# A change to a kernel

A Trainium2 kernel in raw Bass. Each change is traced through the code before it is run; then its result is given, and at the end why.

## The inputs

The reference program's inputs, by name, type and shape:

~~~text
x: float32 [1024, 512]
src: int32 [16384]
dst: int32 [16384]
edge_weight: float32 [16384]
L0_gnn_W: float32 [512, 512]
L0_gnn_bias: float32 [512]
L0_ffn_Wg: float32 [64, 512]
L0_ffn_bg: float32 [64]
L0_ffn_gamma: float32 [64, 512]
L0_ffn_beta: float32 [64, 512]
L0_ffn_W1: float32 [64, 512, 256]
L0_ffn_b1: float32 [64, 256]
L0_ffn_W3: float32 [64, 512, 256]
L0_ffn_b3: float32 [64, 256]
L0_ffn_W2: float32 [64, 256, 512]
L0_ffn_b2: float32 [64, 512]
L0_ffn_gs: float32 [512]
L0_ffn_bs: float32 [512]
L0_ffn_Ws1: float32 [512, 32]
L0_ffn_bs1: float32 [32]
L0_ffn_Ws3: float32 [512, 32]
L0_ffn_bs3: float32 [32]
L0_ffn_Ws2: float32 [32, 512]
L0_ffn_bs2: float32 [512]
~~~

## The kernel

This version passes the check below. Parts that the changes do not touch are left out, as marked.

~~~python
import numpy as np
import concourse.bass as bass
from concourse import mybir
from contextlib import ExitStack
N, D = 1024, 512
EDGES = 16384
EXPERTS, HID, HS = 64, 256, 32
EPS = 1e-5
P = 128
NB = N // P
DC = D // P
HC = HID // P
TILES = EDGES // P
WIN = 16
QUAD = 4
CAP = 80
ROUNDS = -(-N // CAP)
LIST = ROUNDS * CAP
# ... lines 19 to 24 stand in the diff
    f32, i32, u32 = mybir.dt.float32, mybir.dt.int32, mybir.dt.uint32
    ALU = mybir.AluOpType
    ACT = mybir.ActivationFunctionType
    AX = mybir.AxisListType.X
    ds = bass.ds
    ctx = ExitStack()
    with ctx:
        def sb(name, shape, dt=f32):
            return ctx.enter_context(nc.sbuf_tensor(name, shape, dt))
        def sem(name):
            return ctx.enter_context(nc.semaphore(name))
        nx_rows = nc.dram_tensor("nx_rows", (N, D), f32).ap()
        slots = nc.dram_tensor("slots", (EXPERTS * LIST, REC), f32).ap()
        y_rows = nc.dram_tensor("y_rows", (2 * N, D), f32).ap()
        w13 = sb("w13", [P, RING, 2, DC, HID])
        w2 = sb("w2", [P, RING, HC, D])
        X = sb("X", [P, NB, D])
        A = sb("A", [P, (N + WIN) * 8])
        HW = sb("HW", [P, NB, D])
        GW = sb("GW", [P, DC, D])
        osl = sb("osl", [P, 2, 8, P])
        M = sb("M", [P, 2, QUAD, P])
        xh = sb("xh", [P, 2, D])
        xhT = sb("xhT", [P, 2, DC, P])
        AT = sb("AT", [P, 2, NB, P])
        eT = sb("eT", [P, 3, P])
        wrow = sb("wrow", [1, 2 * P])
        wbase = wrow[:, P:2 * P].bitcast(i32)
        rounds_sb = sb("rounds_sb", [1, 2], i32)
        ident = sb("ident", [P, P])
        ones = sb("ones", [P, P])
        iota = sb("iota", [P, P])
        tokcol = sb("tokcol", [P, 1])
        eps_c = sb("eps_c", [P, 1])
        mhalf = sb("mhalf", [P, 1])
        stats = sb("stats", [P, 6 * NB])
# ... lines 61 to 65 left out
        R = sb("R", [P, DC, P])
        bc = sb("bc", [P, P])
        rowWg = sb("rowWg", [P, EXPERTS])
        gs4 = sb("gs4", [P, 2, DC])
        small = sb("small", [P, 256])
        raw_wg, raw_g, raw_b = AT[0:64, 0, 0:4, :], AT[0:64, 0, 4:8, :], AT[0:64, 1, 0:4, :]
        raw_b13 = AT[0:64, 1, 4:8, :]
        edge_src, edge_dst = xhT[:, 0, 0, :].bitcast(i32), xhT[:, 0, 1, :].bitcast(i32)
        edge_w = xhT[:, 0, 2, :]
        d8 = xhT[:, 0, 3, :].bitcast(i32)
        shi = xhT[:, 1, 0, :].bitcast(i32)
# ... lines 77 to 84 stand in the diff
        route_buf = osl[:, :, :, :].rearrange("p a b c -> p (a b c)")
        xt = route_buf[:, 0:512]
        nx = [route_buf[:, 512:1024], xh[:, 0, :]]
        tmp = route_buf[:, 1024:1536]
        nxT = [xhT[:, i, :, :] for i in range(2)]
# ... lines 90 to 116 stand in the diff
        mv2 = small[:, 16:32].rearrange("p (s a) -> p s a", a=2)
        ve1, r1, nm1 = small[:, 32:40], small[:, 40:48], small[:, 48:56]
        ve2, r2, nm2, s2 = small[:, 56:64], small[:, 64:72], small[:, 72:80], small[:, 80:88]
# ... lines 120 to 137 stand in the diff
        x_in = [sem(f"x_in{i}") for i in range(4)]
        late_in = sem("late_in")
        consts = sem("consts")
        sentinel_out = sem("sentinel_out")
        dve_chain = sem("dve_chain")
# ... lines 143 to 146 left out
        edges_ready = sem("edges_ready")
# ... lines 148 to 150 left out
        wsb_ready = sem("wsb_ready")
        sums_done = sem("sums_done")
        stats_ready = sem("stats_ready")
        std_ready = sem("std_ready")
        xh_ready = sem("xh_ready")
        xhT_ps = sem("xhT_ps")
# ... lines 157 to 163 stand in the diff
        a_chain = sem("a_chain")
        win_chain = sem("win_chain")
# ... lines 166 to 176 left out
        stack_ready, rank_ps, stackT_ready, rank_read = (sem(s) for s in (
            "stack_ready", "rank_ps", "stackT_ready", "rank_read"))
        z_ps, z_added = sem("z_ps"), sem("z_added")
        rec_ready = sem("rec_ready")
        rec_out = [sem(f"rec_out{i}") for i in range(2)]
        count_ready, count_ps = sem("count_ready"), sem("count_ps")
        tokens_ready = sem("tokens_ready")
        xg_clear = sem("xg_clear")
        w_in = [sem(f"w_in{i}") for i in range(RING)]
# ... lines 186 to 195 stand in the diff
        held = sem("held")
        def hold(engine):
            engine.sem_inc(held, 1)
# ... lines 199 to 202 left out
        @block.sync
        def _(sp):
# ... lines 205 to 214 stand in the diff
            sp.dma_start(raw_b13[:, 0:2, :], b1.rearrange(v3, c=HC)).then_inc(raw_in, 16)
            sp.dma_start(raw_b13[:, 2:4, :], b3.rearrange(v3, c=HC)).then_inc(raw_in, 16)
            sp.dma_start(gs4[:, 0, :], gs.rearrange("(p c) -> p c", c=DC)).then_inc(small_in, 16)
            sp.dma_start(gs4[:, 1, :], bs.rearrange("(p c) -> p c", c=DC)).then_inc(small_in, 16)
            sp.dma_start(bc[:, 0:64], bg.partition_broadcast(P)).then_inc(small_in, 16)
            sp.dma_start(bc[:, 64:96], bs1.partition_broadcast(P)).then_inc(small_in, 16)
# ... lines 221 to 226 stand in the diff
                sp.dma_start(w13[:, u, 0, :, :].rearrange("p c h -> p (c h)"), W1v[e]).then_inc(w_in[u], 16)
                sp.dma_start(w13[:, u, 1, :, :].rearrange("p c h -> p (c h)"), W3v[e]).then_inc(w_in[u], 16)
# ... lines 229 to 244 left out
            with sp.Fori(0, R2) as r:
# ... lines 246 to 253 left out
                with sp.If(r + 1 < R2):
                    for u in range(RING):
# ... lines 256 to 264 stand in the diff
            for s in range(NB):
                sp.wait_ge(fin_ready, s + 1)
                sp.dma_start(out[s * P:(s + 1) * P, :], X[:, s, :]).then_inc(out_done, 16)
            sp.wait_ge(out_done, 16 * NB)
        @block.gpsimd
        def _(pool):
# ... lines 271 to 273 left out
            g.affine_select(out=ident[:, :], in_=ones[:, :], pattern=[[-1, P]], compare_op=ALU.is_equal,
                            fill=0.0, base=0, channel_multiplier=1).then_inc(consts, 1)
            g.iota(iota[:, :], pattern=[[1, P]], base=0, channel_multiplier=0,
                   allow_small_or_imprecise_dtypes=True).then_inc(consts, 1)
            g.iota(tokcol[:, :], pattern=[[1, 1]], base=0, channel_multiplier=1,
# ... lines 279 to 299 stand in the diff
                ins.then_inc(pool_chain, 1)
                pool.wait_ge(pool_chain, pool_n[0])
            def scatter_records(s):
                pool.wait_ge(rec_ready, s + 1)
# ... lines 304 to 311 stand in the diff
            for s in range(NB + 2):
# ... lines 313 to 321 left out
                if s < NB:
                    pool.wait_ge(mv2_ready, s + 1)
                    link(g.tensor_scalar(ve2[:, c], mv2[:, s, 1:2], EPS, None, ALU.add))
                    link(g.tensor_tensor(r2[:, c], ve2[:, c], mhalf[:, :], ALU.pow))
                    link(g.tensor_tensor(s2[:, c], ve2[:, c], r2[:, c], ALU.mult))
# ... lines 327 to 335 stand in the diff
            R2 = pool.value_load(rounds_sb[0:1, 1:2], min_val=1, max_val=ROUNDS)
            def gather(col, b):
                g.indirect_dma_start(xg[b], None, nx_rows, bass.IndirectOffsetOnAxis(ap=idx_g[:, col:col + 1], axis=0),
                                     bounds_check=N - 1, oob_is_err=False).then_inc(xg_in[b], 16)
# ... lines 340 to 374 stand in the diff
                group(0, True, False)
# ... lines 376 to 383 stand in the diff
            a.memzero(A[:, :]).then_inc(a_chain, 1)
            act.wait_ge(raw_transposed, 1)
            a.copy(R[:, :, 0:64], bank[2][:, 0:256].rearrange("p (c e) -> p c e", c=DC)).then_inc(raw_evac, 1)
            a.copy(gT[:, :, :].rearrange("p c e -> p (c e)"), bank[2][:, 256:512]).then_inc(raw_evac, 1)
            act.wait_ge(raw_transposed, 2)
            a.copy(bT[:, :, :].rearrange("p c e -> p (c e)"), bank[3][:, 0:256]).then_inc(raw_evac, 1)
# ... lines 390 to 402 stand in the diff
            at_half(0)
# ... lines 404 to 427 left out
            with act.Fori(0, R2) as r:
                def group(g, first):
                    base = r * EXPERTS + g * RING
                    def silu(u):
                        act.wait_ge(h_ps, base + u + 1)
                        for m in range(HC):
                            ins = a.activation(sl[u % 2][:, m, :], bank[2 + u % 2][:, m * CAP:(m + 1) * CAP], ACT.Silu,
                                               bias=b13T[:, 0, m, ds(g * RING + u, 1)])
# ... lines 436 to 444 stand in the diff
                        if u:
# ... lines 446 to 452 left out
        def _(dve):
            v = nc.vector
            chain = [0]
            def link(ins):
# ... lines 457 to 473 stand in the diff
            link(v.tensor_copy(eT[:, :, :].rearrange("p a t -> p (a t)"), bank[0][:, 0:3 * P]))
            link(v.tensor_copy(wrow[:, :], bank[1][0:1, 0:2 * P]))
            link(v.tensor_reduce(rounds_sb[0:1, 0:1], wrow[:, P:2 * P], AX, ALU.max))
            v.tensor_copy(wbase, wrow[:, 0:P]).then_inc(edges_ready, 1)
# ... lines 478 to 500 stand in the diff
            R1 = dve.value_load(rounds_sb[0:1, 0:1], min_val=1, max_val=N // WIN)
            def sum_pair(r, j, with_x):
                if with_x:
                    for u in range(2):
                        b = j * 2 + u
                        v.tensor_scalar(xh[:, u, :], X[:, ds(b, 1), :].rearrange("p a n -> p (a n)"),
                                        mv[:, ds(b, 1), 0], rstd[:, ds(b, 1)],
# ... lines 508 to 531 stand in the diff
            with dve.If(more > 1):
                with dve.Fori(1, R1) as r:
                    w = dve.snap(r * 3)
                    v.tensor_scalar(eT[:, 0, :], eT[:, 0, :], float(P), None, ALU.subtract).then_inc(win_chain, 1)
                    v.tensor_scalar(wrow[:, 0:P], wrow[:, 0:P], float(P), None, ALU.add).then_inc(win_chain, 1)
                    dve.wait_ge(win_chain, w - 1)
                    v.tensor_scalar(wbase, wrow[:, 0:P], float(8 * N), None, ALU.min).then_inc(win_chain, 1)
                    dve.wait_ge(win_chain, w)
                    hold(dve)
                    with dve.Fori(0, NB // 2) as j:
# ... lines 542 to 550 stand in the diff
            def relu_add(s):
# ... lines 552 to 555 left out
                v.scalar_tensor_tensor(X[:, s, :], tmp, 0.0, X[:, s, :], ALU.max, ALU.add).then_inc(x1_ready, 1)
                dve.wait_ge(x1_ready, s + 1)
                link(v.bn_stats(st6, X[:, s, :]))
# ... lines 559 to 612 stand in the diff
                    relu_add(s)
                if 2 <= s < NB + 2:
                    rank(s - 2)
                    if s == NB + 1:
# ... lines 617 to 621 left out
                        v.tensor_copy(rounds_sb[0:1, 1:2], nround).then_inc(tokens_ready, 1)
                if s < NB:
                    dve.wait_ge(xt_ready, s + 1)
                    link(v.bn_stats(st6, xt))
                    v.bn_aggr(mv2[:, s, :], st6).then_inc(mv2_ready, 1)
            dve.wait_ge(tokens_ready, 1)
            R2 = dve.value_load(rounds_sb[0:1, 1:2], min_val=1, max_val=ROUNDS)
            with dve.Fori(0, R2) as r:
                dve.wait_ge(list_ps, r + 1)
                v.tensor_copy(TOK, bank[6][0:CAP, 0:64])
                v.tensor_copy(DROW, bank[6][0:CAP, 64:128])
                v.tensor_copy(CW, bank[6][0:CAP, 128:192]).then_inc(list_ready, 1)
                def rows(gi, u, count):
                    dve.wait_ge(xe_ps, count)
                    b = u % 2
                    for c in range(DC):
                        e = gi * RING + u
                        ins = v.tensor_scalar(xe[b][:, c, :], bank[b][:, c * CAP:(c + 1) * CAP], gT[:, c, ds(e, 1)],
                                              bT[:, c, ds(e, 1)], ALU.mult, ALU.add)
                    ins.then_inc(xe_ready, 1)
                rows(0, 0, r * EXPERTS + 1)
                def group(gi, last):
                    base = r * EXPERTS + gi * RING
                    for u in range(RING):
# ... lines 646 to 648 left out
                        for m in range(HC):
                            ins = v.scalar_tensor_tensor(hT[u % 2][:, m, :], bank[4 + u % 2][:, m * CAP:(m + 1) * CAP],
                                                         b13T[:, 1, m, ds(gi * RING + u, 1)], sl[u % 2][:, m, :],
                                                         ALU.add, ALU.mult)
                        ins.then_inc(hT_ready, 1)
# ... lines 654 to 661 stand in the diff
                v.tensor_tensor(X[:, s, :], X[:, s, :], yfin[:, s, 1, :], ALU.add).then_inc(fin_ready, 1)
        @block.tensor
        def _(pe):
# ... lines 665 to 682 left out
                ins = t.transpose(bank[3][:, 256 + 64 * c:320 + 64 * c], raw_b13[:, c, :], id64)
# ... lines 684 to 689 stand in the diff
                ins = t.matmul(bank[1][:, 320:384], ones[:, :], Wsb[:, c, :], start=(c == 0), stop=(c == DC - 1))
            ins.then_inc(sums_done, 1)
            pe.wait_ge(edges_ready, 1)
            R1 = pe.value_load(rounds_sb[0:1, 0:1], min_val=1, max_val=N // WIN)
            pe.wait_ge(gw_in, 16)
            def pair(r, j, with_x):
                half = pe.snap((r * (NB // 2) + j) * 4)
                quad = pe.snap(half * 2)
                for u in range(2):
                    if with_x:
                        pe.wait_ge(xh_ready, j * 2 + u + 1)
                        for c in range(DC):
                            ins = t.transpose(bank[4 + u][:, c * P:(c + 1) * P], xh[:, u, c:c + DC * (P - 1) + 1:DC], ident[:, :])
                        ins.then_inc(xhT_ps, 1)
# ... lines 704 to 709 stand in the diff
                                           M[:, q % 2, k, :], start=True, stop=True)
                        ins.then_inc(quad_done[q % 2], 1)
                    if with_x:
                        pe.wait_ge(xhT_ready, j * 2 + u + 1)
                        for c in range(DC):
                            ins = t.matmul(bank[6 + u][:, :], xhT[:, u, c, :], GW[:, c, :], start=(c == 0), stop=(c == DC - 1))
                        ins.then_inc(hw_ps, 1)
# ... lines 717 to 787 left out
            with pe.Fori(0, R2) as r:
                pe.wait_ge(list_in, (r + 1) * 16)
                hold(pe)
                for a in range(3):
# ... lines 792 to 805 stand in the diff
                        pe.wait_ge(xe_ready, base + u + 1)
# ... lines 807 to 812 left out
                    def down(u):
                        pe.wait_ge(hT_ready, base + u + 1)
                        for m in range(HC):
                            ins = t.matmul(bank[6 + u % 2][0:CAP, :], hT[u % 2][:, m, :], w2[:, u, m, :],
                                           start=(m == 0), stop=(m == HC - 1))
# ... lines 818 to 824 stand in the diff
                    down(RING - 1)
# ... lines 826 to 847 left out
~~~

## The check

Each version is built for the chip and then run in the instruction-level simulator with its race detector on. The run must end, and the outputs must be finite and agree with the reference within bounds. A version can fail by a data race, a semaphore race, a deadlock, NaN or inf, wrong values, a read of memory that it has not written, or a refusal by the build. The simulator fills memory that was never written with NaN and refuses most reads of bytes that still belong to an earlier tile.

## Change 1, to the kernel above

~~~diff
--- before.py
+++ after.py
@@ -19,6 +19,8 @@
 REC = 4
 RING = 8
 GROUPS = EXPERTS // RING
+XG, AHEAD = 8, 6
+YS = 4
 NOWHERE = 60000.0
 def moe_gnn(nc, x, src, dst, ew, W, bias, Wg, bg, gamma, beta, W1, b1, W3, b3, W2, b2,
             gs, bs, Ws1, bs1, Ws3, bs3, Ws2, bs2, out):
@@ -77,8 +79,8 @@
         slo = xhT[:, 1, 1, :].bitcast(i32)
         key = xhT[:, 1, 2, :]
         slof = xhT[:, 1, 3, :]
-        Ws = xh[:, 0, 0:4 * 64].rearrange("p (c n) -> p c n", c=DC)
-        Wsb = xh[:, 0, 4 * 64:8 * 64].rearrange("p (c n) -> p c n", c=DC)
+        Ws = HW[:, NB - 1, 0:4 * 64].rearrange("p (c n) -> p c n", c=DC)
+        Wsb = HW[:, NB - 1, 4 * 64:8 * 64].rearrange("p (c n) -> p c n", c=DC)
         sentinel = HW[:, 0:5, :].rearrange("p b d -> p (b d)")[:, 0:EXPERTS * LIST * REC // P]
         biasB = M[:, 0, :, :].rearrange("p a b -> p (a b)")
         stackB = M[0:97, 1, :, :].rearrange("p a b -> p (a b)")
@@ -90,27 +92,35 @@
         vr = route_buf[:, 1536:1664]
         er = route_buf[:, 1664:1760]
         sg = route_buf[:, 1760:1856]
-        oh = [[GW[:, 0, 128 * i + 64 * k:128 * i + 64 * k + 64] for k in range(2)] for i in range(2)]
+        oh = [GW[:, 0, 128 * i:128 * i + 128].rearrange("p (k e) -> p k e", k=2) for i in range(2)]
         Mk = [GW[:, 1, 64 * i:64 * i + 64] for i in range(2)]
         C = GW[:, 1, 128:192]
         tb = GW[:, 1, 192:256]
         junk = GW[:, 1, 256:320]
         hsig = GW[:, 1, 320:352]
+        slot = GW[:, 1, 352:352 + 2 * NB].bitcast(i32).rearrange("p (s k) -> p s k", k=2)
+        weighted = GW[:, 1, 384:448]
         stack = [GW[:, 2, 128 * i:128 * i + 97] for i in range(2)]
         before = GW[:, 0, 256:384]
         stackT = [GW[0:97, 3, 128 * i:128 * i + 128] for i in range(2)]
         late = A[:, :]
-        xg = [late[0:CAP, 512 * i:512 * i + 512] for i in range(2)]
-        xe = [late[:, 1024 + 320 * i:1344 + 320 * i].rearrange("p (c t) -> p c t", c=DC) for i in range(2)]
-        sl = [late[:, 1664 + 160 * i:1824 + 160 * i].rearrange("p (m t) -> p m t", m=HC) for i in range(2)]
-        hT = [late[:, 1984 + 160 * i:2144 + 160 * i].rearrange("p (m t) -> p m t", m=HC) for i in range(2)]
-        ysb = [late[0:CAP, 2304 + 512 * i:2816 + 512 * i] for i in range(2)]
-        L = late[0:EXPERTS, 3328:3328 + CAP * REC]
-        TOK = late[0:CAP, 3648:3648 + 64].bitcast(i32)
-        DROW = late[0:CAP, 3712:3712 + 64].bitcast(i32)
-        CW = late[0:CAP, 3776:3776 + 64]
-        idx_g = late[0:CAP, 3840:3840 + 10].bitcast(i32)
-        idx_s = late[0:CAP, 3856:3856 + 8].bitcast(i32)
+        xg = [late[0:CAP, 512 * i:512 * i + 512] for i in range(XG)]
+        o = 512 * XG
+        ysb = [late[0:CAP, o + 512 * i:o + 512 * i + 512] for i in range(YS)]
+        o += 512 * YS
+        xe = [late[:, o + 320 * i:o + 320 * i + 320].rearrange("p (c t) -> p c t", c=DC) for i in range(2)]
+        o += 640
+        sl = [late[:, o + 160 * i:o + 160 * i + 160].rearrange("p (m t) -> p m t", m=HC) for i in range(2)]
+        o += 320
+        hT = [late[:, o + 160 * i:o + 160 * i + 160].rearrange("p (m t) -> p m t", m=HC) for i in range(2)]
+        o += 320
+        L = late[0:EXPERTS, o:o + CAP * REC]
+        o += CAP * REC
+        TOK = late[0:CAP, o:o + 64].bitcast(i32)
+        DROW = late[0:CAP, o + 64:o + 128].bitcast(i32)
+        CW = late[0:CAP, o + 128:o + 192]
+        idx_g = late[0:CAP, o + 192:o + 192 + RING + AHEAD].bitcast(i32)
+        idx_s = late[0:CAP, o + 208:o + 208 + RING].bitcast(i32)
         yfin = w13[:, 0:4, :, :, :].rearrange("p r a c h -> p (r a c h)").rearrange(
             "p (s k d) -> p s k d", s=NB, k=2)
         mv1 = small[:, 0:16].rearrange("p (s a) -> p s a", a=2)
@@ -120,18 +130,18 @@
         m8, i8 = small[:, 88:96], small[:, 96:104].bitcast(u32)
         idf = [small[:, 104 + 2 * i:106 + 2 * i] for i in range(2)]
         ssum, rsum = small[:, 108:109], small[:, 109:110]
-        cw = [small[:, 110 + 2 * i:112 + 2 * i] for i in range(2)]
         pos = small[:, 114:116]
-        slot = [small[:, 116 + 2 * i:118 + 2 * i].bitcast(i32) for i in range(2)]
-        rec = [small[:, 120 + 8 * i:128 + 8 * i].rearrange("p (k a) -> p k a", k=2) for i in range(2)]
+        key8 = [small[:, 120 + 32 * i:128 + 32 * i] for i in range(2)]
+        w8 = [small[:, 128 + 32 * i:136 + 32 * i] for i in range(2)]
+        rec = small[:, 192:192 + NB * 2 * REC].rearrange("p (s k a) -> p s k a", k=2, a=REC)
         mn, mx, nwin = small[:, 136:137], small[:, 137:138], small[:, 138:139]
         spanf, spani = small[:, 139:140], small[:, 140:141].bitcast(i32)
         st6 = small[:, 142:148]
-        caps = small[0:1, 150:150 + ROUNDS]
-        over = small[0:1, 170:170 + ROUNDS]
-        most, nround = small[0:1, 185:186], small[0:1, 186:187]
-        stdv = small[:, 192:200]
-        lo8 = [small[:, 200 + 8 * i:208 + 8 * i] for i in range(2)]
+        rowz = GW[0:1, 0, 384:448]
+        caps = rowz[0:1, 0:ROUNDS]
+        over = rowz[0:1, 16:16 + ROUNDS]
+        most, nround = rowz[0:1, 32:33], rowz[0:1, 33:34]
+        stdv = ve2
         bank = [ctx.enter_context(nc.psum_tensor(f"bank{i}", [P, 512], f32)) for i in range(8)]
         edges_in, gw_in, raw_in, small_in, ws_in = (sem(s) for s in (
             "edges_in", "gw_in", "raw_in", "small_in", "ws_in"))
@@ -157,7 +167,7 @@
         xhT_ready = sem("xhT_ready")
         hw_ps = sem("hw_ps")
         hw_ready = sem("hw_ready")
-        lo_copied = sem("lo_copied")
+        key_copied, osl_chain, m_pool = sem("key_copied"), sem("osl_chain"), sem("m_pool")
         osl_ready = sem("osl_ready")
         m_ready = sem("m_ready")
         quad_done = [sem("first_quad_done"), sem("second_quad_done")]
@@ -186,10 +196,10 @@
         list_in, list_ps, list_ready = sem("list_in"), sem("list_ps"), sem("list_ready")
         list_tok = sem("list_tok")
         idx_copied = sem("idx_copied")
-        xg_in = [sem(f"xg_in{i}") for i in range(2)]
+        xg_in = [sem(f"xg_in{i}") for i in range(XG)]
         xe_ps, xe_ready, h_ps, sl_ready, hT_ready, y_ps, y_ready = (sem(s) for s in (
             "xe_ps", "xe_ready", "h_ps", "sl_ready", "hT_ready", "y_ps", "y_ready"))
-        y_out = [sem(f"y_out{i}") for i in range(2)]
+        y_out = [sem(f"y_out{i}") for i in range(YS)]
         fin_in = [sem(f"fin_in{i}") for i in range(NB)]
         fin_ready = sem("fin_ready")
         out_done = sem("out_done")
@@ -205,10 +215,6 @@
             edge_view = [a.rearrange("(t p) -> t p", p=P) for a in (dst, src, ew)]
             for to, a in zip((edge_dst, edge_src, edge_w), edge_view):
                 sp.dma_start(to, a).then_inc(edges_in, 16)
-            xv = x.rearrange("(b p) d -> p b d", p=P)
-            for i in range(4):
-                sp.dma_start(X[:, 2 * i:2 * i + 2, :], xv[:, 2 * i:2 * i + 2, :]).then_inc(x_in[i], 16)
-            sp.dma_start(GW[:, :, :], W.rearrange("(p c) n -> p c n", c=DC)).then_inc(gw_in, 16)
             v3 = "e (c d) -> e c d"
             for to, a in ((raw_wg, Wg), (raw_g, gamma), (raw_b, beta)):
                 sp.dma_start(to, a.rearrange(v3, c=4)).then_inc(raw_in, 16)
@@ -221,6 +227,10 @@
             sp.dma_start(bc[:, 96:128], bs3.partition_broadcast(P)).then_inc(small_in, 16)
             sp.dma_start(Ws[:, :, 0:32], Ws1.rearrange("(p c) n -> p c n", c=DC)).then_inc(ws_in, 16)
             sp.dma_start(Ws[:, :, 32:64], Ws3.rearrange("(p c) n -> p c n", c=DC)).then_inc(ws_in, 16)
+            xv = x.rearrange("(b p) d -> p b d", p=P)
+            for i in range(4):
+                sp.dma_start(X[:, 2 * i:2 * i + 2, :], xv[:, 2 * i:2 * i + 2, :]).then_inc(x_in[i], 16)
+            sp.dma_start(GW[:, :, :], W.rearrange("(p c) n -> p c n", c=DC)).then_inc(gw_in, 16)
             sp.wait_ge(consts, 6)
             sp.dma_start(slots.rearrange("(p n) r -> p (n r)", p=P), sentinel).then_inc(sentinel_out, 16)
             def load_expert(e, u):
@@ -256,9 +266,9 @@
                         used = sp.snap(r * EXPERTS + (EXPERTS - RING + u + 1))
                         sp.wait_ge(y_ps, used)
                         load_expert(u, u)
-            last = sp.snap(R2 * (16 * EXPERTS // 2))
+            last = sp.snap(R2 * (16 * EXPERTS // YS))
             yv = y_rows.rearrange("(k s p) d -> s p k d", k=2, p=P)
-            for i in range(2):
+            for i in range(YS):
                 sp.wait_ge(y_out[i], last)
             for s in range(NB):
                 sp.dma_start(yfin[:, s, :, :], yv[s]).then_inc(fin_in[s], 16)
@@ -279,21 +289,47 @@
                    allow_small_or_imprecise_dtypes=True).then_inc(consts, 1)
             g.memset(mhalf[:, :], -0.5).then_inc(consts, 1)
             g.memset(sentinel, NOWHERE).then_inc(consts, 1)
-            pool.wait_ge(consts, 6)
+            g.memset(rec, 0.0).then_inc(consts, 1)
+            pool.wait_ge(consts, 7)
+            g.iota(rec[:, :, :, 0], pattern=[[P, NB], [0, 2]], base=0, channel_multiplier=1,
+                   allow_small_or_imprecise_dtypes=True).then_inc(consts, 1)
+            g.iota(rec[:, :, :, 1], pattern=[[P, NB], [N, 2]], base=0, channel_multiplier=1,
+                   allow_small_or_imprecise_dtypes=True).then_inc(consts, 1)
+            pool.wait_ge(small_in, 80)
+            pool.wait_ge(ws_in, 32)
+            for c in range(DC):
+                g.tensor_scalar(R[:, c, 64:128], Ws[:, c, :], gs4[:, 0, c:c + 1], None, ALU.mult)
+                ins = g.tensor_scalar(Wsb[:, c, :], Ws[:, c, :], gs4[:, 1, c:c + 1], None, ALU.mult)
+            ins.then_inc(wsb_ready, 1)
             pool.wait_ge(edges_ready, 1)
             R1 = pool.value_load(rounds_sb[0:1, 0:1], min_val=1, max_val=N // WIN)
-            with pool.Fori(0, R1) as r:
-                with pool.Fori(0, NB // 2) as j:
-                    for h in range(4):
-                        at = (r * (NB // 2) + j) * 4 + h
-                        g.tensor_copy(lo8[h % 2], eT[:, 1, ds(j * 32 + 8 * h, 8)]).then_inc(lo_copied, 1)
-                        pool.wait_ge(lo_copied, at + 1)
+            def pair(r, j, first):
+                half = (r * (NB // 2) + j) * 4
+                for h in range(4):
+                    if not first or h >= 2:
+                        pool.wait_ge(m_pool, (half + (h - 1)) * 2)
                         hold(pool)
-                        for k in range(8):
-                            ins = g.tensor_scalar(osl[:, h % 2, k, :], iota[:, :], lo8[h % 2][:, k:k + 1], None, ALU.is_equal)
-                        ins.then_inc(osl_ready, 1)
-                        pool.wait_ge(a_chain, at * 8 + 1)
+                    g.tensor_copy(key8[h % 2], eT[:, 0, ds(j * 32 + 8 * h, 8)]).then_inc(key_copied, 1)
+                    g.tensor_copy(w8[h % 2], eT[:, 2, ds(j * 32 + 8 * h, 8)]).then_inc(key_copied, 1)
+                    pool.wait_ge(key_copied, (half + (h + 1)) * 2)
+                    for q in (2 * h, 2 * h + 1):
+                        if not first or q >= 2:
+                            pool.wait_ge(quad_done[q % 2], half + q // 2)
                         hold(pool)
+                        for k in range(QUAD - 1):
+                            t = (q % 2) * QUAD + k
+                            ins = g.tensor_scalar(M[:, q % 2, k, :], iota[:, :], key8[h % 2][:, t:t + 1], w8[h % 2][:, t:t + 1],
+                                                  ALU.is_equal, ALU.mult)
+                        ins.then_inc(m_pool, 1)
+            pair(0, 0, True)
+            with pool.Fori(1, NB // 2) as j:
+                pair(0, j, False)
+            with pool.If(R1 > 1):
+                with pool.Fori(1, R1) as r:
+                    pool.wait_ge(win_chain, r * 3)
+                    hold(pool)
+                    with pool.Fori(0, NB // 2) as j:
+                        pair(r, j, False)
             pool_n = [0]
             def link(ins):
                 pool_n[0] += 1
@@ -304,8 +340,8 @@
                 if s == 0:
                     pool.wait_ge(sentinel_out, 16)
                 for k in range(2):
-                    g.indirect_dma_start(slots, bass.IndirectOffsetOnAxis(ap=slot[s % 2][:, k:k + 1], axis=0),
-                                         rec[s % 2][:, k, :], None).then_inc(rec_out[s % 2], 16)
+                    g.indirect_dma_start(slots, bass.IndirectOffsetOnAxis(ap=slot[:, s, k:k + 1], axis=0),
+                                         rec[:, s, k, :], None).then_inc(rec_out[s % 2], 16)
             pool.wait_ge(edges_ready, 3)
             link(g.affine_select(out=before, in_=ones[:, :], pattern=[[1, P]], compare_op=ALU.is_gt,
                                  fill=0.0, base=0, channel_multiplier=-1))
@@ -327,9 +363,8 @@
                     link(g.tensor_tensor(nm2[:, c], mv2[:, s, 0:1], r2[:, c], ALU.mult))
                     g.tensor_scalar(nm2[:, c], nm2[:, c], -1.0, None, ALU.mult).then_inc(r2_ready, 1)
             pool.wait_ge(at_ps, 2 * NB)
-            g.memset(xg[0], 0.0).then_inc(xg_clear, 1)
-            g.memset(xg[1], 0.0).then_inc(xg_clear, 1)
-            pool.wait_ge(xg_clear, 2)
+            g.memset(late[0:CAP, 0:512 * XG], 0.0).then_inc(xg_clear, 1)
+            pool.wait_ge(xg_clear, 1)
             pool.wait_ge(nx_out[0], 16 * NB // 2)
             pool.wait_ge(nx_out[1], 16 * NB // 2)
             pool.wait_ge(tokens_ready, 1)
@@ -340,35 +375,36 @@
             def scatter(u, count):
                 pool.wait_ge(y_ready, count)
                 hold(pool)
-                g.indirect_dma_start(y_rows, bass.IndirectOffsetOnAxis(ap=idx_s[:, u:u + 1], axis=0), ysb[u % 2], None,
-                                     bounds_check=2 * N - 1, oob_is_err=False).then_inc(y_out[u % 2], 16)
+                g.indirect_dma_start(y_rows, bass.IndirectOffsetOnAxis(ap=idx_s[:, u:u + 1], axis=0), ysb[u % YS], None,
+                                     bounds_check=2 * N - 1, oob_is_err=False).then_inc(y_out[u % YS], 16)
             with pool.Fori(0, R2) as r:
                 pool.wait_ge(list_ready, r + 1)
                 hold(pool)
-                g.tensor_copy(idx_g[:, 0:2], TOK[:, 0:2]).then_inc(idx_copied, 1)
+                g.tensor_copy(idx_g[:, 0:AHEAD], TOK[:, 0:AHEAD]).then_inc(idx_copied, 1)
                 pool.wait_ge(idx_copied, r * (2 * GROUPS + 1) + 1)
                 hold(pool)
-                gather(0, 0)
-                gather(1, 1)
+                for u in range(AHEAD):
+                    gather(u, u)
                 def group(gi, first, last):
-                    n = RING if last else RING + 2
+                    n = RING if last else RING + AHEAD
                     base = r * EXPERTS + gi * RING
-                    pool.wait_ge(xg_in[0], (r * (EXPERTS // 2) + gi * (RING // 2) + 1) * 16)
-                    pool.wait_ge(xg_in[1], (r * (EXPERTS // 2) + gi * (RING // 2) + 1) * 16)
+                    for b in range(AHEAD):
+                        pool.wait_ge(xg_in[b], (r * GROUPS + gi + 1) * 16)
                     hold(pool)
                     g.tensor_copy(idx_g[:, 0:n], TOK[:, ds(gi * RING, n)]).then_inc(idx_copied, 1)
                     if not first:
-                        pool.wait_ge(y_out[0], (r * (EXPERTS // 2) + gi * (RING // 2)) * 16)
-                        pool.wait_ge(y_out[1], (r * (EXPERTS // 2) + gi * (RING // 2)) * 16)
+                        for b in range(YS):
+                            pool.wait_ge(y_out[b], (r * (EXPERTS // YS) + gi * (RING // YS)) * 16)
                         hold(pool)
                     g.tensor_copy(idx_s[:, :], DROW[:, ds(gi * RING, RING)]).then_inc(idx_copied, 1)
                     pool.wait_ge(idx_copied, r * (2 * GROUPS + 1) + gi * 2 + 3)
                     hold(pool)
                     for u in range(RING):
-                        if not (last and u >= RING - 2):
-                            pool.wait_ge(xe_ps, base + u + 1)
-                            hold(pool)
-                            gather(u + 2, u % 2)
+                        if not (last and u >= RING - AHEAD):
+                            if not first or u + AHEAD >= XG:
+                                pool.wait_ge(xe_ps, base + (u + AHEAD - XG + 1))
+                                hold(pool)
+                            gather(u + AHEAD, (u + AHEAD) % XG)
                         if u:
                             scatter(u - 1, base + u)
                     scatter(RING - 1, base + RING)
@@ -376,8 +412,8 @@
                 with pool.Fori(1, GROUPS - 1) as gi:
                     group(gi, False, False)
                 group(GROUPS - 1, False, True)
-                for i in range(2):
-                    pool.wait_ge(y_out[i], (r + 1) * (16 * EXPERTS // 2))
+                for b in range(YS):
+                    pool.wait_ge(y_out[b], (r + 1) * (16 * EXPERTS // YS))
         @block.scalar
         def _(act):
             a = nc.scalar
@@ -390,13 +426,44 @@
             a.copy(b13T[:, :, :, :].rearrange("p a m e -> p (a m e)"), bank[3][:, 256:512]).then_inc(raw_evac, 1)
             act.wait_ge(stats_ready, 1)
             a.activation(stdv, mv[:, :, 1], ACT.Sqrt, bias=eps_c[:, :]).then_inc(std_ready, 1)
+            act.wait_ge(edges_ready, 1)
+            R1 = act.value_load(rounds_sb[0:1, 0:1], min_val=1, max_val=N // WIN)
             act.wait_ge(sentinel_out, 16)
-            with act.Fori(0, NB // 2) as j:
-                for u in range(2):
-                    act.wait_ge(xhT_ps, j * 2 + u + 1)
-                    a.copy(xhT[:, u, :, :].rearrange("p c n -> p (c n)"), bank[4 + u][:, :]).then_inc(xhT_ready, 1)
-                    act.wait_ge(hw_ps, j * 2 + u + 1)
-                    a.copy(HW[:, ds(j * 2 + u, 1), :].rearrange("p a n -> p (a n)"), bank[6 + u][:, :]).then_inc(hw_ready, 1)
+            act.wait_ge(sums_done, 1)
+            def one_hots(half, j, h, first):
+                if not first or h >= 2:
+                    act.wait_ge(quad_done[1], half + (h - 1))
+                for k in range(8):
+                    ins = a.activation(osl[:, h % 2, k, :], iota[:, :], ACT.Abs, bias=eT[:, 1, ds(j * 32 + 8 * h + k, 1)])
+                ins.then_inc(osl_chain, 1)
+                act.wait_ge(osl_chain, half + (h + 1))
+                a.activation(osl[:, h % 2, :, :], osl[:, h % 2, :, :], ACT.Relu, scale=-1.0, bias=1.0).then_inc(osl_ready, 1)
+            def x_transposed(g, u):
+                act.wait_ge(xhT_ps, g + 1)
+                a.copy(xhT[:, u, :, :].rearrange("p c n -> p (c n)"), bank[4 + u][:, :]).then_inc(xhT_ready, 1)
+            def x_times_w(g, u):
+                act.wait_ge(hw_ps, g + 1)
+                a.copy(HW[:, ds(g, 1), :].rearrange("p a n -> p (a n)"), bank[6 + u][:, :]).then_inc(hw_ready, 1)
+            def pair(j, first):
+                half = j * 4
+                one_hots(half, j, 0, first)
+                if not first:
+                    x_times_w(j * 2 - 1, 1)
+                x_transposed(j * 2, 0)
+                one_hots(half, j, 1, first)
+                one_hots(half, j, 2, first)
+                x_times_w(j * 2, 0)
+                x_transposed(j * 2 + 1, 1)
+                one_hots(half, j, 3, first)
+            pair(0, True)
+            with act.Fori(1, NB // 2) as j:
+                pair(j, False)
+            x_times_w(NB - 1, 1)
+            with act.If(R1 > 1):
+                with act.Fori(1, R1) as r:
+                    with act.Fori(0, NB // 2) as j:
+                        for h in range(4):
+                            one_hots((r * (NB // 2) + j) * 4, j, h, False)
             def at_half(s):
                 act.wait_ge(at_ps, 2 * s + 1)
                 a.copy(AT[:, s % 2, 0:4, :].rearrange("p k n -> p (k n)"), bank[2 * (s % 2)][:, :]).then_inc(at_act, 1)
@@ -436,9 +503,9 @@
                         ins.then_inc(sl_ready, 1)
                     def result(u):
                         act.wait_ge(y_ps, base + u + 1)
-                        if not first or u >= 2:
-                            act.wait_ge(y_out[u % 2], (r * (EXPERTS // 2) + g * (RING // 2) + u // 2) * 16)
-                        a.activation(ysb[u % 2], bank[6 + u % 2][0:CAP, :], ACT.Copy,
+                        if not first or u >= YS:
+                            act.wait_ge(y_out[u % YS], (r * (EXPERTS // YS) + g * (RING // YS) + u // YS) * 16)
+                        a.activation(ysb[u % YS], bank[6 + u % 2][0:CAP, :], ACT.Copy,
                                      scale=CW[:, ds(g * RING + u, 1)]).then_inc(y_ready, 1)
                     for u in range(RING):
                         silu(u)
@@ -457,17 +524,28 @@
                 chain[0] += 1
                 ins.then_inc(dve_chain, 1)
                 dve.wait_ge(dve_chain, chain[0])
+            def mark(ins):
+                chain[0] += 1
+                ins.then_inc(dve_chain, 1)
+                return chain[0]
+            def need(*marks):
+                dve.wait_ge(dve_chain, max(marks))
             link(v.memset(eps_c[:, :], EPS))
             dve.wait_ge(edges_in, 48)
-            link(v.tensor_scalar(d8, edge_dst, 3, None, ALU.arith_shift_left))
-            link(v.tensor_scalar(shi, edge_src, 7, None, ALU.arith_shift_right))
-            link(v.tensor_scalar(slo, edge_src, P - 1, None, ALU.bitwise_and))
-            link(v.tensor_tensor(key, d8, shi, ALU.add))
-            link(v.tensor_copy(slof, slo))
-            link(v.tensor_reduce(mn, d8, AX, ALU.min))
-            link(v.tensor_reduce(mx, d8, AX, ALU.max))
-            link(v.tensor_scalar(key, key, mn, None, ALU.subtract))
-            link(v.tensor_tensor(spani, mx, mn, ALU.subtract))
+            c_d8 = mark(v.tensor_scalar(d8, edge_dst, 3, None, ALU.arith_shift_left))
+            c_hi = mark(v.tensor_scalar(shi, edge_src, 7, None, ALU.arith_shift_right))
+            c_lo = mark(v.tensor_scalar(slo, edge_src, P - 1, None, ALU.bitwise_and))
+            need(c_d8)
+            mark(v.tensor_reduce(mn, d8, AX, ALU.min))
+            c_mx = mark(v.tensor_reduce(mx, d8, AX, ALU.max))
+            need(c_hi)
+            c_key = mark(v.tensor_tensor(key, d8, shi, ALU.add))
+            need(c_lo, c_mx)
+            mark(v.tensor_scalar(slof, slo, -1.0, None, ALU.mult))
+            c_sp = mark(v.tensor_tensor(spani, mx, mn, ALU.subtract))
+            need(c_key)
+            mark(v.tensor_scalar(key, key, mn, None, ALU.subtract))
+            need(c_sp)
             link(v.tensor_scalar(spani, spani, 7, None, ALU.arith_shift_right))
             v.tensor_scalar(nwin, spani, 1.0, None, ALU.add).then_inc(edge_prepped, 1)
             dve.wait_ge(edges_transposed, 1)
@@ -478,23 +556,11 @@
             for b in range(NB):
                 if b % 2 == 0:
                     dve.wait_ge(x_in[b // 2], 16)
-                link(v.bn_stats(stats[:, 6 * b:6 * b + 6], X[:, b, :]))
+                c_st = mark(v.bn_stats(stats[:, 6 * b:6 * b + 6], X[:, b, :]))
+            need(c_st)
+            for b in range(NB):
                 ins = v.bn_aggr(mv[:, b, :], stats[:, 6 * b:6 * b + 6])
-                if b < NB - 1:
-                    link(ins)
-                else:
-                    ins.then_inc(stats_ready, 1)
-            dve.wait_ge(small_in, 80)
-            dve.wait_ge(ws_in, 32)
-            for c in range(DC):
-                link(v.tensor_scalar(R[:, c, 64:128], Ws[:, c, :], gs4[:, 0, c:c + 1], None, ALU.mult))
-                ins = v.tensor_scalar(Wsb[:, c, :], Ws[:, c, :], gs4[:, 1, c:c + 1], None, ALU.mult)
-                if c < DC - 1:
-                    link(ins)
-            ins.then_inc(wsb_ready, 1)
-            dve.wait_ge(sums_done, 1)
-            link(v.tensor_copy(rowWg[:, :], bank[1][:, 256:320]))
-            link(v.tensor_tensor(bc[:, 64:128], bc[:, 64:128], bank[1][:, 320:384], ALU.add))
+            ins.then_inc(stats_ready, 1)
             dve.wait_ge(std_ready, 1)
             link(v.reciprocal(rstd[:, :], stdv))
             dve.wait_ge(edges_ready, 1)
@@ -508,24 +574,25 @@
                                         ALU.subtract, ALU.mult).then_inc(xh_ready, 1)
                 done = dve.snap((r * (NB // 2) + j) * 4)
                 added = dve.snap(done * (2 * QUAD))
-                def sums(q):
-                    dve.wait_ge(quad_done[q % 2], done + (q // 2 + 1))
+                def bases(q):
                     _, at = nc.values_load_multi_w_load_instructions(
                         wbase[0:1, ds(j * 32 + QUAD * q, QUAD)], engines=[mybir.EngineType.DVE],
                         min_val=0, max_val=8 * N, skip_runtime_bounds_check_because="DVE bounded them by min and the keys are >= 0")
+                    return at
+                def sums(q, at):
+                    dve.wait_ge(quad_done[q % 2], done + (q // 2 + 1))
                     for k in range(QUAD):
                         to = A[:, ds(at[k], P)]
                         dve.wait_ge(a_chain, added + (QUAD * q + k + 1))
                         v.tensor_tensor(to, to, bank[2 + q % 2][:, k * P:(k + 1) * P], ALU.add).then_inc(a_chain, 1)
                 for q in range(8):
-                    for k in range(QUAD):
-                        t = j * 32 + QUAD * q + k
-                        ins = v.tensor_scalar(M[:, q % 2, k, :], iota[:, :], eT[:, 0, ds(t, 1)], eT[:, 2, ds(t, 1)],
-                                              ALU.is_equal, ALU.mult)
-                    ins.then_inc(m_ready, 1)
+                    t, k = j * 32 + (QUAD * q + QUAD - 1), QUAD - 1
+                    v.tensor_scalar(M[:, q % 2, k, :], iota[:, :], eT[:, 0, ds(t, 1)], eT[:, 2, ds(t, 1)],
+                                    ALU.is_equal, ALU.mult).then_inc(m_ready, 1)
                     if q:
-                        sums(q - 1)
-                sums(7)
+                        sums(q - 1, at)
+                    at = bases(q)
+                sums(7, at)
             with dve.Fori(0, NB // 2) as j:
                 sum_pair(0, j, True)
             more = dve.snap(R1)
@@ -542,9 +609,14 @@
                         sum_pair(r, j, False)
             dve.wait_ge(a_chain, R1 * TILES + 1)
             dve.wait_ge(hw_ps, NB)
+            dve.wait_ge(sums_done, 1)
+            link(v.tensor_copy(rowWg[:, :], bank[1][:, 256:320]))
+            link(v.tensor_tensor(bc[:, 64:128], bc[:, 64:128], bank[1][:, 320:384], ALU.add))
             v.memset(C, 0.0).then_inc(edges_ready, 1)
             dve.wait_ge(edges_ready, 2)
-            v.memset(junk, 0.0).then_inc(edges_ready, 1)
+            for i in range(2):
+                ins = v.memset(stack[i][:, 96:97], 1.0)
+            ins.then_inc(edges_ready, 1)
             def at_half(s):
                 dve.wait_ge(at_ps, 2 * s + 2)
                 v.tensor_copy(AT[:, s % 2, 4:8, :].rearrange("p k n -> p (k n)"), bank[2 * (s % 2) + 1][:, :]).then_inc(at_dve, 1)
@@ -559,54 +631,58 @@
                 v.bn_aggr(mv1[:, s, :], st6).then_inc(mv1_ready, 1)
             def route(t):
                 i = t % 2
+                cw = rec[:, t, :, 2]
                 dve.wait_ge(route_ps, t + 1)
-                link(v.scalar_tensor_tensor(tb, rowWg[:, :], mv2[:, t, 0:1], bc[:, 0:64], ALU.mult, ALU.add))
+                c_tb = mark(v.scalar_tensor_tensor(tb, rowWg[:, :], mv2[:, t, 0:1], bc[:, 0:64], ALU.mult, ALU.add))
+                mark(v.tensor_tensor(vr[:, 64:128], bank[7][:, 64:128], bc[:, 64:128], ALU.add))
+                need(c_tb)
                 link(v.scalar_tensor_tensor(vr[:, 0:64], bank[7][:, 0:64], s2[:, t:t + 1], tb, ALU.mult, ALU.add))
-                link(v.tensor_tensor(vr[:, 64:128], bank[7][:, 64:128], bc[:, 64:128], ALU.add))
                 v.tensor_scalar(er, vr[:, 0:96], -87.0, None, ALU.max).then_inc(vr_ready, 1)
+                if t >= 1:
+                    add_shared(t - 1)
                 dve.wait_ge(er_ready, t + 1)
                 link(v.tensor_scalar(er, er, 1.0, None, ALU.add))
                 link(v.reciprocal(sg, er))
-                link(v.max(m8, sg[:, 0:64]))
-                link(v.max_index(i8, m8, sg[:, 0:64]))
-                link(v.tensor_copy(idf[i], i8[:, 0:2]))
-                link(v.tensor_tensor(ssum, m8[:, 0:1], m8[:, 1:2], ALU.add))
-                link(v.reciprocal(rsum, ssum))
-                link(v.tensor_scalar(cw[i], m8[:, 0:2], rsum, None, ALU.mult))
-                for k in range(2):
-                    link(v.tensor_scalar(oh[i][k], iota[:, 0:64], idf[i][:, k:k + 1], None, ALU.is_equal))
-                link(v.tensor_scalar(tb, oh[i][0], cw[i][:, 0:1], None, ALU.mult))
-                link(v.scalar_tensor_tensor(stack[i][:, 0:64], oh[i][1], cw[i][:, 1:2], tb, ALU.mult, ALU.add))
-                link(v.tensor_tensor(Mk[i], oh[i][0], oh[i][1], ALU.add))
-                link(v.tensor_tensor(hsig, vr[:, 64:96], sg[:, 64:96], ALU.mult))
-                link(v.tensor_tensor(stack[i][:, 64:96], hsig, vr[:, 96:128], ALU.mult))
-                v.memset(stack[i][:, 96:97], 1.0).then_inc(stack_ready, 1)
+                c_m8 = mark(v.max(m8, sg[:, 0:64]))
+                c_hs = mark(v.tensor_tensor(hsig, vr[:, 64:96], sg[:, 64:96], ALU.mult))
+                need(c_m8)
+                c_i8 = mark(v.max_index(i8, m8, sg[:, 0:64]))
+                c_ss = mark(v.tensor_tensor(ssum, m8[:, 0:1], m8[:, 1:2], ALU.add))
+                need(c_hs, c_i8)
+                c_id = mark(v.tensor_copy(idf[i], i8[:, 0:2]))
+                mark(v.tensor_tensor(stack[i][:, 64:96], hsig, vr[:, 96:128], ALU.mult))
+                need(c_ss, c_id)
+                c_rs = mark(v.reciprocal(rsum, ssum))
+                c_oh = mark(v.tensor_tensor(oh[i], iota[:, 0:64].unsqueeze(1).broadcast_to([P, 2, 64]),
+                                            idf[i].unsqueeze(2).broadcast_to([P, 2, 64]), ALU.is_equal))
+                need(c_rs)
+                c_cw = mark(v.tensor_scalar(cw, m8[:, 0:2], rsum, None, ALU.mult))
+                need(c_oh)
+                mark(v.tensor_tensor(Mk[i], oh[i][:, 0, :], oh[i][:, 1, :], ALU.add))
+                need(c_cw)
+                link(v.tensor_scalar(weighted, oh[i][:, 0, :], rec[:, t, 0, 2:3], None, ALU.mult))
+                v.scalar_tensor_tensor(stack[i][:, 0:64], oh[i][:, 1, :], rec[:, t, 1, 2:3], weighted,
+                                       ALU.mult, ALU.add).then_inc(stack_ready, 1)
             def rank(t):
                 i = t % 2
                 dve.wait_ge(rank_ps, t + 1)
                 v.tensor_copy(stackT[i], bank[7][0:97, 0:P]).then_inc(stackT_ready, 1)
                 for k in range(2):
-                    link(v.tensor_tensor_reduce(out=junk, in0=oh[i][k], in1=bank[7][:, 128:192], scale=1.0, scalar=0.0,
-                                                op0=ALU.mult, op1=ALU.add, accum_out=pos[:, k:k + 1]))
-                if t >= 2:
-                    dve.wait_ge(rec_out[i], 32 * (t // 2))
-                link(v.scalar_tensor_tensor(slot[i], idf[i], float(LIST), pos, ALU.mult, ALU.add))
-                for k in range(2):
-                    link(v.tensor_scalar(rec[i][:, k, 0:1], tokcol[:, :], float(P * t), None, ALU.add))
-                    link(v.tensor_scalar(rec[i][:, k, 1:2], tokcol[:, :], float(P * t + N * k), None, ALU.add))
-                    link(v.tensor_copy(rec[i][:, k, 2:3], cw[i][:, k:k + 1]))
-                    link(v.memset(rec[i][:, k, 3:4], 0.0))
-                v.tensor_tensor(C, C, Mk[i], ALU.add).then_inc(rec_ready, 1)
-                dve.wait_ge(rec_ready, t + 1)
+                    c_pos = mark(v.tensor_tensor_reduce(out=junk if k else tb, in0=oh[i][:, k, :], in1=bank[7][:, 128:192],
+                                                        scale=1.0, scalar=0.0, op0=ALU.mult, op1=ALU.add,
+                                                        accum_out=pos[:, k:k + 1]))
+                mark(v.tensor_tensor(C, C, Mk[i], ALU.add))
+                need(c_pos)
+                v.scalar_tensor_tensor(slot[:, t, :], idf[i], float(LIST), pos, ALU.mult, ALU.add).then_inc(rec_ready, 1)
+            def add_shared(t):
+                dve.wait_ge(z_ps, t + 1)
+                v.tensor_tensor(X[:, t, :], X[:, t, :], bank[6][:, :], ALU.add).then_inc(z_added, 1)
             at_half(0)
             for s in range(NB + 3):
                 if s + 1 < NB:
                     if s >= 1:
                         dve.wait_ge(out_ps, s)
                     at_half(s + 1)
-                if s >= 3:
-                    dve.wait_ge(z_ps, s - 2)
-                    v.tensor_tensor(X[:, s - 3, :], X[:, s - 3, :], bank[6][:, :], ALU.add).then_inc(z_added, 1)
                 if 2 <= s < NB + 2:
                     route(s - 2)
                 if s < NB:
@@ -654,8 +730,8 @@
                 with dve.Fori(0, GROUPS - 1) as gi:
                     group(gi, False)
                 group(GROUPS - 1, True)
-                for i in range(2):
-                    dve.wait_ge(y_out[i], (r + 1) * (16 * EXPERTS // 2))
+                for i in range(YS):
+                    dve.wait_ge(y_out[i], (r + 1) * (16 * EXPERTS // YS))
             for s in range(NB):
                 dve.wait_ge(fin_in[s], 16)
                 link(v.tensor_tensor(X[:, s, :], X[:, s, :], yfin[:, s, 0, :], ALU.add))
@@ -684,6 +760,7 @@
             ins.then_inc(raw_transposed, 1)
             pe.wait_ge(raw_evac, 4)
             pe.wait_ge(wsb_ready, 1)
+            pe.wait_ge(edges_ready, 1)
             for c in range(DC):
                 t.matmul(bank[1][:, 256:320], ones[:, :], R[:, c, 0:64], start=(c == 0), stop=(c == DC - 1))
             for c in range(DC):
@@ -704,6 +781,7 @@
                     for q in range(4 * u, 4 * u + 4):
                         if q % 2 == 0:
                             pe.wait_ge(osl_ready, half + (q // 2 + 1))
+                        pe.wait_ge(m_pool, quad + (q + 1))
                         pe.wait_ge(m_ready, quad + (q + 1))
                         for k in range(QUAD):
                             ins = t.matmul(bank[2 + q % 2][:, k * P:(k + 1) * P], osl[:, (q // 2) % 2, (q % 2) * QUAD + k, :],
@@ -792,14 +870,14 @@
                     ins = t.transpose(bank[6][0:CAP, 64 * a:64 * a + 64], L[:, a:a + REC * (CAP - 1) + 1:REC], ident[0:64, 0:64])
                 ins.then_inc(list_ps, 1)
                 def rows(u, count):
-                    pe.wait_ge(xg_in[u % 2], count * 16)
+                    pe.wait_ge(xg_in[u % XG], count * 16)
                     for c in range(DC):
-                        ins = t.transpose(bank[u % 2][:, c * CAP:(c + 1) * CAP], xg[u % 2][:, c:c + DC * (P - 1) + 1:DC], ident[0:CAP, 0:CAP])
+                        ins = t.transpose(bank[u % 2][:, c * CAP:(c + 1) * CAP], xg[u % XG][:, c:c + DC * (P - 1) + 1:DC], ident[0:CAP, 0:CAP])
                     ins.then_inc(xe_ps, 1)
-                rows(0, r * (EXPERTS // 2) + 1)
+                rows(0, r * GROUPS + 1)
                 def group(gi, last):
                     base = r * EXPERTS + gi * RING
-                    pairs = r * (EXPERTS // 2) + gi * (RING // 2)
+                    turn = r * GROUPS + gi
                     uses = (r * GROUPS + gi + 1) * 48
                     def up(u):
                         pe.wait_ge(w_in[u], uses)
@@ -818,7 +896,7 @@
                         ins.then_inc(y_ps, 1)
                     for u in range(RING):
                         if not (last and u == RING - 1):
-                            rows(u + 1, pairs + ((u + 1) // 2 + 1))
+                            rows(u + 1, turn + ((u + 1) // XG + 1))
                         up(u)
                         if u:
                             down(u - 1)
~~~

### Trace

1. Hunks in order.
- Constants XG=8, AHEAD=6, YS=4.
- `Ws`, `Wsb` move from xh to `HW[:, NB-1, 0:512]`.
- `oh` becomes one [P,2,64] view; `slot`, `weighted` enter GW row 1; the late A layout grows.
- small: `cw`, `lo8` go; `key8`, `w8` enter and `rec` moves to 192:256; `caps`, `over`, `most`, `nround` go to `GW[0:1,0,384:448]`; `stdv = ve2`.
- Semaphores: `lo_copied` becomes `key_copied`, `osl_chain`, `m_pool`; xg_in has 8, y_out has 4.
- SP: the x and W loads go later; `last` is divided by YS.
- Pool: rec iotas, R and Wsb, three of each four M tiles.
- ACT: osl by Abs then Relu, interleaved with the xhT and HW copies.
- DVE: mark/need, split bases/sums, route/rank reordered, z add moved.
- PE: waits on edges_ready and m_pool; ring of 8 for xg.

2. Late layout. xg 0:4096, ysb 4096:6144, xe to 6784, sl to 7104, hT to 7424, L to 7744, TOK 7744, DROW 7808, CW 7872 to 7936, idx_g 7936:7950, idx_s 7952:7960. A has (1024+16)*8 = 8320 columns. ROUNDS=13 and LIST=1040. All fits, and idx_g needs RING+AHEAD=14. The last middle group gi=6 copies TOK 48:62, below 64.

3. small overlaps. mv1 0:16, mv2 16:32, ve1..s2 32:88, m8 88:96, i8 96:104, idf 104:108, ssum/rsum 108:110, pos 114:116. key8: 120:128 and 152:160. w8: 128:136 and 160:168. mn.. 136:141, st6 142:148. rec 192:192+64=256. The old caps at 150 and over at 170 moved, so key8[1] does not meet them. stdv=ve2 56:64: ACT writes it, DVE's reciprocal reads it before the sums; Pool writes ve2 only after mv2_ready from DVE, in the later stage. Ordered.

4. GW row 1: 352:368 slot, 384:448 weighted, junk 256:320, hsig 320:352. Row 0: oh 0:256, before 256:384, rowz 384:448. GW holds W until the last hw matmul. DVE waits `hw_ps, NB` before writing `C`; Pool writes `before` after `edges_ready, 3`. The increments are one early, one from C, one from the stack memsets, so order holds. The `ins.then_inc` stands only on the second stack memset, but both columns are DVE-written in order on a FIFO engine.

5. `Ws` in `HW[:,7,:]`: sentinel spans 64*1040*4/128 = 2080 columns, rows 0 to 4.06, so `HW[:, 0:5]`; row 7 is free. HW row 7 is written by ACT's x_times_w(7,1) after hw_ps 8. Readers of Wsb are PE's sums matmuls, with sums_done waited by ACT before pairs. Readers of Ws are Pool, before wsb_ready. Closed.

6. Pool's R writes: `a.copy(R[:, :, 0:64]` by ACT touches other columns. Pool waits small_in 80: gs, bs, bg, bs1, bs3 are five DMAs, 80. ws_in 32 is two. Pool's last `ins` increments wsb_ready; eight ops precede in one engine, each core on its own partitions with completion in order. PE waits for it. The four R multiplies lack their own increments, but Pool finishes them in order before the last.

7. New PE wait `edges_ready, 1` before the sums: bank[1] 256:384 against DVE's read `bank[1][0:1, 0:2*P]`, same bank. DVE increments edges_ready after that read, so no conflict. Does a cycle arise? DVE reaches edges_ready through edges_transposed, which PE does earlier by the passing order; it no longer waits sums_done until after the sums. `a.activation(stdv...)` waits stats_ready; DVE computes stats after edges_ready. PE: edges_ready, sums. ACT: stats, edges, sentinel_out, sums_done. Sentinel needs SP consts 6. The read of bank[1] at 256:384 by DVE now comes after the sums; is bank[1] rewritten in between? pair uses banks 2..7 only: bank[2+q%2], bank[4+u], bank[6+u]. After the pairs, the at transposes write `bank[2*(s%2)+1]`, so bank[1] for s=0. Does PE wait for DVE's rowWg reads before that? Those PE lines, 717 to 787, are left out.

8. DVE reads bank[1] after `hw_ps, NB` and a_chain; PE's first at transposes need A complete. A is complete at a_chain R1*128+1, incremented by DVE before rowWg. If PE waits only a_chain, its writes to `bank[1]` for s=0 race with DVE's `rowWg` read. PE also needs `HW` ready (hw_ready) for later matmuls, but transposes of A need only a_chain. In the before code, rowWg was read ahead of the sums, so no guard against it was needed. A candidate guard: edges_ready ≥ 2 or 3, incremented after the two links. The semaphore is named edges_ready and its count of 3 is waited by Pool before it writes `before`. Whether PE waits `edges_ready, 3` before the at transposes is unseen in the left-out lines, which are unchanged by the diff.

9. consts. Sentinel memset is the sixth increment or fewer: ones, ident, iota, tokcol, mhalf, sentinel make six. SP waits `consts, 6`. SP's wait of 6 is met when sentinel is written; Pool's own wait becomes 7 for the rec memset, which precedes the two rec iotas. Closed.

10. The window pass. Pool's key8 for h waits `m_pool ≥ (half+h-1)*2`, the last use of that slot (half h-2). M slot q waits `quad_done[q%2] ≥ half + q//2`, matching use q-2. ACT's osl for h waits `quad_done[1] ≥ half+h-1`. For half=0: h=2 needs 1 and h=3 needs 2; PE reaches both with osl_ready 2, so there is no cycle. `key_copied` rises by two per half: (half+h+1)*2. For r=1, Pool waits win_chain 3, which DVE makes after sums(7) of round 0.

11. ACT interleave. PE overwrites bank[6] at pair j after xhT_ready 2j+1, and x_times_w(2j-2) and x_transposed(2j-1) stand earlier on ACT. Bank[7]: x_times_w(2j-1) precedes x_transposed(2j). xhT[:,u] is rewritten only after hw_ps of its last reader. The one-hot is 1-|iota-lo| clipped at zero, with slof negated to match. Closed.

12. Expert loop. xg slot (u+6)%8: u=2 of the first group refills slot 0 after xe_ps base+1; rows(7+1) is group-internal, u/8=0, giving turn+1. Each slot gets 8 gathers per round, r*GROUPS+gi+1. ysb: EXPERTS/YS = 16 per slot per round, in agreement with `last`. Closed.

13. The shared-expert add. Before, the loop `for s in range(NB + 3)` did the add at s=3..10 for X[:,0]..X[:,7], z_added reaching 8. After, the add is `if t >= 1: add_shared(t - 1)` inside route(t), called only under `if 2 <= s < NB + 2`. At s=2, t=0: none. At s=3, t=1: add_shared(0). At s=9, t=7: add_shared(6). At s=10 the route and rank branches are skipped and nothing is added. Is add_shared(7) called elsewhere? The hunk is whole, lines 617 to 621 are untouched and cannot hold a name that is new, and no later hunk names it. So X[:,7,:] never receives its shared part and z_added stops at 7.

14. Who waits on z_added 8? Those lines are left out. What they must hold follows from the passing code: DVE read bank[6] for tile 7 at s=10, after tokens_ready (s=9), and PE's list transposes write `bank[6][0:CAP, ...]` in the expert loop. Between that read and DVE's `list_ps` wait the only DVE increment printed is z_added. A kernel free of races must therefore order the transposes by z_added reaching NB. With 7 as the final count that wait never ends, and DVE waits list_ps behind it. Should the wait be absent, tokens 896 to 1023 come out wrong instead.

15. Weighing. The dropped add_shared(7) is certain on every schedule. It leads first to a stall on z_added before the expert loop, and failing that to wrong values in the last token block. The bank[1] question of step 8 is only possible. Forecast: a hang, with wrong values the runner-up.

Verdict before the run: it deadlocks (chance of passing: 3 in 100).

### Result

The version deadlocked.

~~~text
DeadlockException: Deadlock detected!
simulate(): machine quiescent with 8 timeline(s) still parked — deadlock:
  The program has branches, so an instruction said to be still to come may never run.
  Core 0: PE is stuck at I-5116 (EventSemaphore, just before kernel.py:865): z_added (Sem162) is 7 and must be >= 8. Everything found on this core that adds to it has run; DVE I-3966 (TensorTensor, kernel.py:679) is the last in program order.
  Core 0: SP is stuck at I-5651 (FusedRegOps, just before kernel.py:237): y_ps (Sem196) is 0 and must be >= 1. PE I-5222 (Matmult, kernel.py:894) would add 1, but comes 63 instructions after I-5116, where PE is stuck; 15 more instructions would add to it.
  Core 0: PL is stuck at I-950 (EventSemaphore, just before kernel.py:383): list_ready (Sem180) is 0 and must be >= 1. DVE I-4028 (TensorCopy, kernel.py:709) would add 1, but comes 2 instructions after I-4026, where DVE is stuck.
  Core 0: DVE is stuck at I-4026 (TensorCopy, kernel.py:707): list_ps (Sem179) is 0 and must be >= 1. PE I-5139 (Matmult, kernel.py:870) would add 1, but comes 10 instructions after I-5116, where PE is stuck.
  Core 0: ACT is stuck at I-5772 (FusedRegOps, just before kernel.py:501): list_ready (Sem180) is 0 and must be >= 1. DVE I-4028 (TensorCopy, kernel.py:709) would add 1, but comes 2 instructions after I-4026, where DVE is stuck.
~~~

## Trying a fix

Steps 13 and 14 found this fault. PE stands at I-5116 because `z_added` is 7 and must be 8; DVE I-3966 is the last add. DVE, Pool and ACT park on `list_ps` and `list_ready`, SP on `y_ps`, all behind it. The repair must supply `add_shared(NB - 1)`.

~~~diff
--- before.py
+++ after.py
@@ -701,4 +701,5 @@
                     link(v.bn_stats(st6, xt))
                     v.bn_aggr(mv2[:, s, :], st6).then_inc(mv2_ready, 1)
+            add_shared(NB - 1)
             dve.wait_ge(tokens_ready, 1)
             R2 = dve.value_load(rounds_sb[0:1, 1:2], min_val=1, max_val=ROUNDS)
~~~

The added call runs after `rank(NB - 1)`, so its wait for `z_ps` 8 has its producer ahead of it, and it brings `z_added` to 8 before DVE waits for `list_ps`. It is the place in DVE's order where the passing version added tile 7. The expert loop now runs for the first time; its ring counts for `xg_in` and `y_out` agree on recount, so a hidden race there is the main risk. Chance of passing: 86 in 100.

The patched version passed the check.

The run confirms that the added call ends the stall and that the final output agrees with the reference within bounds; the patched version was not run on a chip. The patch cures the fault, because it supplies the missing add as well as its increment. It gives up no part of the change: tiles 0 to 6 still add inside `route`. A branch for `s == NB + 2` in the loop would also do. PE's increments of `z_ps` stand on left-out lines, so that the added call's wait for 8 is met rests on the run.

## Why change 1 failed

A wait for at least a count needs increments in the program that reach the count; the Trainium skill's page "Debugging Trainium Hangs" names unsatisfiable semaphore waits as a cause of hangs. Before the change, `if s >= 3:` inside `for s in range(NB + 3)` ran the add for every tile, the last trip included. A chip would hang as well, since no instruction is left to raise the count. Not run on a chip.

The trace in hindsight. The forecast before the first run was right: step 13 decided it by counting the adds. Step 14 inferred from the printed code a PE wait that stands on left-out lines, and the message confirms it.

Step 12 is false in "rows(7+1) is group-internal, u/8=0, giving turn+1": `rows(u + 1, turn + ((u + 1) // XG + 1))` at u = 7 is the next group's first row, (7 + 1) // 8 is 1, and the count is turn + 2. Step 6 miscounts in "eight ops precede": the loop has eight multiplies, so seven precede the last. Step 10 names the M slot loosely, since the slot is q % 2; its count is right.

Step 8 left the order of DVE's `rowWg` read of bank[1] against PE's later writes open, on left-out lines. The patched version leaves those lines as they were, and the check reported no race there, in the simulator only.

To carry over. When a step of a loop moves to a place that runs under another condition, recount its trips at both ends: each tile must still get the step, and the count of its semaphore increments must still reach every wait on it.
